# A change to a kernel

A Trainium2 kernel in raw Bass. Each change is traced through the code before it is run; then its result is given, and at the end why.

## The inputs

From the reference program:

~~~python
kernel_name = 'mk_sandwich_d2_jaxref_r8_40e147'
~~~

The reference program's inputs, by name, type and shape:

~~~text
L0_attn_x: float32 [2, 1024, 128]
L0_attn_w: float32 [128]
L0_attn_u: float32 [128]
L0_attn_rk: float32 [128]
L0_attn_rv: float32 [128]
L0_attn_rr: float32 [128]
L0_attn_crk: float32 [128]
L0_attn_crr: float32 [128]
L0_attn_Wk: float32 [128, 128]
L0_attn_Wv: float32 [128, 128]
L0_attn_Wr: float32 [128, 128]
L0_attn_Wck: float32 [512, 128]
L0_attn_Wcv: float32 [128, 512]
L0_attn_Wcr: float32 [128, 128]
L0_attn_ln1_g: float32 [128]
L0_attn_ln1_b: float32 [128]
L0_attn_ln2_g: float32 [128]
L0_attn_ln2_b: float32 [128]
L0_ffn_wf: float32 [128, 128]
L0_ffn_uf: float32 [128, 128]
L0_ffn_bf: float32 [128]
L0_ffn_wi: float32 [128, 128]
L0_ffn_ui: float32 [128, 128]
L0_ffn_bi: float32 [128]
L0_ffn_wc: float32 [128, 128]
L0_ffn_uc: float32 [128, 128]
L0_ffn_bc: float32 [128]
L0_ffn_wo: float32 [128, 128]
L0_ffn_uo: float32 [128, 128]
L0_ffn_bo: float32 [128]
L0_ffn_in_c: float32 [128]
L1_attn_Wq: float32 [128, 128]
L1_attn_bq: float32 [128]
L1_attn_Wk: float32 [128, 128]
L1_attn_bk: float32 [128]
L1_attn_Wv: float32 [128, 128]
L1_attn_bv: float32 [128]
L1_attn_Wo: float32 [128, 128]
L1_attn_bo: float32 [128]
L1_ffn_w_router: float32 [8, 128]
L1_ffn_w_gate: float32 [8, 352, 128]
L1_ffn_w_up: float32 [8, 352, 128]
L1_ffn_w_down: float32 [8, 128, 352]
~~~

## The kernel

This version passes the check below. Parts that the changes do not touch are left out, as marked.

~~~python
from contextlib import ExitStack
import concourse.bass as bass
from concourse import mybir
ALU = mybir.AluOpType
ACT = mybir.ActivationFunctionType
AXX = mybir.AxisListType.X
F32 = mybir.dt.float32
BF16 = mybir.dt.bfloat16
I32 = mybir.dt.int32
U32 = mybir.dt.uint32
B, T, C = 2, 1024, 128
P = 128
NT = B * T // P
TB = T // P
CH = 512
NCH = B * T // CH
QPB = T // CH
TPC = CH // P
H, D = 16, 8
HG = 4
NG = H // HG
E, FI = 8, 352
FIP = 384
NF = FIP // P
LN_EPS = 1e-5
NEG = -1e38
SCALE = float(D) ** -0.5
BLOCKS = ["wk", "wv", "wr", "wcr", "wck0", "wck1", "wck2", "wck3", "wcv0", "wcv1", "wcv2", "wcv3", "ident",
          "wf", "wi", "wc", "uf", "ui", "uc", "wo", "uo", "aq", "aqr", "ak", "akr", "av", "ao", "row0"]
VECS = ["w", "u", "rk", "rv", "rr", "crk", "crr", "g1", "b1", "g2", "b2", "bf", "bi", "bc", "in_c",
        "bq", "bqr", "bk", "bkr"] + [f"n{k}" for k in range(8)]
ROWS = ["bo", "bv", "bao"]
Q_PART = (0, 0, 0, 1, 1, 2)
K_PART = (0, 1, 2, 0, 1, 0)
NP6 = len(Q_PART)
STK = D * NP6
NPT = 8
GROUPS = B * NG
UNITS = TB * HG
MROW = 96
def sandwich_kernel(nc, x_in, wt_in, vec_in, rows_in, cos_in, sin_in, wg_in, wu_in, wd_in, wrt_in, out):
    ctx = ExitStack()
    with ctx:
        def sb(name, shape, dt=F32):
            return ctx.enter_context(nc.sbuf_tensor(name, shape, dt))
        sems = {}
        def S(name):
            if name not in sems:
                sems[name] = ctx.enter_context(nc.semaphore(name))
            return sems[name]
        X = sb("X", [P, NT, C])
        XN = sb("XN", [P, NT, C])
        TM = sb("TM", [P, NT, C])
        CT = sb("CT", [P, B * T])
        XS = sb("XS", [P, B, T + 1])
        WT = sb("WT", [P, len(BLOCKS) * P])
        VEC = sb("VEC", [P, len(VECS)])
        ROW = sb("ROW", [P, len(ROWS) * P])
        OMV = sb("OMV", [P, 8])
        WMA = sb("WMA", [P, 8 * P])
        WMB = sb("WMB", [P, 8 * P])
        COS = sb("COS", [P, T])
        SIN = sb("SIN", [P, T])
        WG = sb("WG", [P, E, FI])
        WU = sb("WU", [P, E, FI])
        WD = sb("WD", [P, E, NF, C])
        WRT = sb("WRT", [P, E])
        ST = sb("ST", [P, NT, 6])
        MV = sb("MV", [P, NT, 2])
        RS = sb("RS", [P, NT])
        RS2 = sb("RS2", [P, NT])
        NV = sb("NV", [P, NT])
        NI = sb("NI", [P, NT], I32)
        ND = sb("ND", [P, NT])
        GB0 = sb("GB0", [P, 4])
        ARENA = sb("ARENA", [P, 96 * 256])
        ps01 = [ctx.enter_context(nc.psum_tensor(f"bank{i}", [P, CH], F32)) for i in range(2)]
        PSP = [ctx.enter_context(nc.psum_tensor(f"banks{2 + 2 * i}", [P, 2 * CH], F32)) for i in range(2)]
        ps67 = [ctx.enter_context(nc.psum_tensor(f"bank{6 + i}", [P, CH], F32)) for i in range(2)]
        PS = [p[:, :] for p in PSP]
        bank = [ps01[0][:, :], ps01[1][:, :], PSP[0][:, 0:CH], PSP[0][:, CH:], PSP[1][:, 0:CH], PSP[1][:, CH:],
                ps67[0][:, :], ps67[1][:, :]]
        def blk(name):
            k = BLOCKS.index(name)
            return WT[:, k * P:(k + 1) * P]
        def vec(name):
            k = VECS.index(name)
            return VEC[:, k:k + 1]
        def row(name):
            k = ROWS.index(name)
            return ROW[:, k * P:(k + 1) * P]
        ident = blk("ident")
        def arena(kib, n, dt=F32):
            v = ARENA[:, kib * 256:kib * 256 + n]
            return v
        Kc = [arena(0 + 4 * b, T) for b in range(B)]
        Vc = [arena(8 + 4 * b, T) for b in range(B)]
        SR = [arena(16 + 4 * b, T) for b in range(B)]
        DD = [arena(24 + 4 * b, T) for b in range(B)]
        EA = [arena(32 + 4 * b, T) for b in range(B)]
        EB = [arena(40 + 4 * b, T) for b in range(B)]
        MM = [arena(48 + 5 * b, T + 1) for b in range(B)]
        SS = [arena(58 + 5 * b, T + 1) for b in range(B)]
        AA = [arena(68 + 5 * b, T + 1) for b in range(B)]
        SG = [arena(78 + 4 * b, T) for b in range(B)]
        RL = [arena(86 + 2 * k, CH) for k in range(4)]
        KC = [arena(2 * k, CH) for k in range(8)]
        SCR = [arena(24 + 2 * k, CH) for k in range(2)]
        OUT1 = arena(32, B * T).rearrange("p (i c) -> p i c", c=C)
        FG = [arena(0 + 2 * k, CH) for k in range(4)]
        IGT = [arena(8 + 2 * k, CH) for k in range(4)]
        GG = [arena(16 + 2 * k, CH) for k in range(4)]
        CST = [arena(24 + 4 * k, T) for k in range(2)]
        HH = arena(40, B * T).rearrange("p (i c) -> p i c", c=C)
        VS = ARENA[:, 0:32 * 256].rearrange("p (i h e) -> p i h e", h=H, e=32)
        PT = [arena(32 + 4 * k, T) for k in range(NPT)]
        RT1 = [arena(48 + 2 * k, CH) for k in range(2)]
        RT2 = [arena(52 + 2 * k, CH) for k in range(2)]
        PARTS = [ARENA[:, (56 + 3 * k) * 256:(59 + 3 * k) * 256].bitcast(BF16).rearrange("p (s t) -> p s t", s=3)
                 for k in range(2)]
        QS = ARENA[:, 64 * 256:80 * 256].bitcast(BF16).rearrange("p (s h t) -> p s h t", s=2, h=HG)
        KS = ARENA[:, 80 * 256:96 * 256].bitcast(BF16).rearrange("p (s h t) -> p s h t", s=2, h=HG)
        OT = XN
        OE = XS[:, :, :].rearrange("p b t -> p (b t)")[:, 0:T]
        IDB = sb("IDB", [P, P], BF16)
        MX = sb("MX", [P, HG * TB, QPB])
        MQ = sb("MQ", [P, HG * TB])
        MR = sb("MR", [P, HG * TB])
        M3 = sb("M3", [P, 3, HG * TB], BF16)
        M3T = sb("M3T", [3 * HG * TB, P], BF16)
        RDEN = sb("RDEN", [P, QPB, TPC, HG])
        QD = nc.dram_tensor("q_stacks", (P, NP6, B * T), BF16, kind="Internal").ap()
        KD = nc.dram_tensor("k_stacks", (P, NP6, B * T), BF16, kind="Internal").ap()
        SL = [arena(0 + 2 * k, FI) for k in range(2)]
        HB = [arena(4 + 2 * k, FIP) for k in range(2)]
        HT = [arena(8 + 2 * k, FIP) for k in range(2)]
        YO = arena(12, B * T).rearrange("p (i c) -> p i c", c=C)
        LG = sb("LG", [P, NT, E])
        TOP = sb("TOP", [P, NT, 8])
        TIX = sb("TIX", [P, NT, 8], U32)
        TIF = sb("TIF", [P, NT, 2])
        W12 = sb("W12", [P, NT, 2])
        CMB = sb("CMB", [P, NT, E])
        CM2 = sb("CM2", [P, NT, E])
        def side_work(g):
            at = [[] for _ in range(UNITS)]
            if g + 1 < GROUPS:
                todo = [("scores", g + 1, j, qt, kk) for j in range(HG) for qt in range(TB) for kk in range(QPB)]
                last = 26
                for k, op in enumerate(todo):
                    at[k * last // len(todo)].append(op)
                at[29].append(("maxima", g + 1))
            if g >= 1:
                at[9].append(("output", g - 1, 0))
                at[10].append(("output", g - 1, 1))
            return at
        FIRST_SIDE = [("scores", 0, j, qt, kk) for j in range(HG) for qt in range(TB) for kk in range(QPB)]
        FIRST_SIDE += [("maxima", 0)]
        LAST_SIDE = [("output", GROUPS - 1, 0), ("output", GROUPS - 1, 1)]
# ... lines 160 to 163 left out
            def __init__(self, eng, name):
                self.eng, self.sem, self.n = eng, S(name), 0
            def __call__(self, ins):
                ins.then_inc(self.sem, 1)
                self.n += 1
            def sync(self):
                self.eng.wait_ge(self.sem, self.n)
        @block.sync
        def _(sp):
            xv = x_in.rearrange("b (i p) c -> b p i c", p=P)
            n0 = BLOCKS.index("wf") * P
            sp.dma_start(X[:, 0:TB, :], xv[0]).then_inc(S("x_loaded0"), 16)
            sp.dma_start(VEC[:, :], vec_in).then_inc(S("vec_loaded"), 16)
            sp.dma_start(WT[:, 0:n0], wt_in[:, 0:n0]).then_inc(S("w1_loaded"), 16)
            sp.dma_start(X[:, TB:NT, :], xv[1]).then_inc(S("x_loaded1"), 16)
            sp.dma_start(WT[:, n0:], wt_in[:, n0:]).then_inc(S("w2_loaded"), 16)
            sp.dma_start(ROW[:, :], rows_in).then_inc(S("w2_loaded"), 16)
            sp.dma_start(COS[:, :], cos_in).then_inc(S("rope_loaded"), 16)
            sp.dma_start(SIN[:, :], sin_in).then_inc(S("rope_loaded"), 16)
            sp.dma_start(WG[:, :, :], wg_in).then_inc(S("moe_loaded"), 16)
            sp.dma_start(WU[:, :, :], wu_in).then_inc(S("moe_loaded"), 16)
            sp.dma_start(WD[:, :, :, :], wd_in).then_inc(S("moe_loaded"), 16)
            sp.dma_start(WRT[:, :], wrt_in).then_inc(S("moe_loaded"), 16)
            for n in range(2 * NCH):
                c, side = n // 2, n % 2
                sp.wait_ge(S("parts_ready"), n + 1)
                ts = slice(c * CH, (c + 1) * CH)
                src, dst = PARTS[n % 2], (QD, KD)[side]
                at = 0
                for k in (3, 2, 1):
                    if side == 0:
                        s1 = src[:, 3 - k:4 - k, :].to_broadcast([P, k, CH])
                    else:
                        s1 = src[:, 0:k, :]
                    sp.dma_start(dst[:, at:at + k, ts], s1).then_inc(S(f"parts_stored{n % 2}"), 16)
                    at += k
            def load_stacks(g):
                b, h0, slot = g // NG, g % NG * HG, g % 2
                ts = slice(b * T, (b + 1) * T)
                for dst, src in ((QS, QD), (KS, KD)):
                    v = src.rearrange("(h d) s t -> h (d s) t", d=D)[h0:h0 + HG, :, ts].rearrange("h r t -> r h t")
                    sp.dma_start(dst[0:STK, slot, :, :], v).then_inc(S(f"stacks_loaded{slot}"), 16)
            def place_maxima(g):
                sp.wait_ge(S("side_used"), side_at[("maxima", g)] + 1)
                for k in range(3):
                    dst = QS[MROW + k:MROW + k + 1, g % 2, :, :].rearrange("p h (t q) -> p (h t) q", q=P)
                    sp.dma_start(dst, M3T[k * HG * TB:(k + 1) * HG * TB, :]).then_inc(S("maxima_placed"), 16)
            sp.wait_ge(S("stacks_cleared"), 1)
            for k in range(2):
                sp.wait_ge(S(f"parts_stored{k}"), 48 * NCH)
            load_stacks(0)
            load_stacks(1)
            place_maxima(0)
            for g in range(GROUPS):
                if g + 1 < GROUPS:
                    place_maxima(g + 1)
                if g + 2 < GROUPS:
                    sp.wait_ge(S("scores_filled"), UNITS * (g + 1))
                    load_stacks(g + 2)
            ov = out.rearrange("b (i p) c -> b p i c", p=P)
            for b in range(B):
                sp.wait_ge(S(f"x_done{b}"), 1)
                sp.dma_start(ov[b], X[:, b * TB:(b + 1) * TB, :]).then_inc(S("out_stored"), 16)
            sp.wait_ge(S("out_stored"), 32)
        @block.gpsimd
        def _(pool):
            st = Steps(pool, "pool_steps")
            st(pool.memset(XS[:, :, 0:1], 0.0))
            for b in range(B):
                st(pool.memset(MM[b][:, 0:1], NEG))
                st(pool.memset(SS[b][:, 0:1], 1.0))
                last = pool.memset(AA[b][:, 0:1], 0.0)
                if b == B - 1:
                    last.then_inc(S("scan_starts_set"), 1)
                else:
                    st(last)
            pool.wait_ge(S("vec_loaded"), 16)
            pool.wait_ge(S("w1_loaded"), 16)
            for k, name in enumerate(("rk", "rv", "rr", "crr", "crk")):
                st(pool.tensor_scalar(OMV[:, k:k + 1], vec(name), -1.0, 1.0, ALU.mult, ALU.add))
            st.sync()
            for k, name in enumerate(("rk", "rv", "rr", "crr")):
                pool.tensor_scalar(WMA[:, k * P:(k + 1) * P], WT[:, k * P:(k + 1) * P], vec(name), None, ALU.mult)
                pool.tensor_scalar(WMB[:, k * P:(k + 1) * P], WT[:, k * P:(k + 1) * P], OMV[:, k:k + 1], None,
                                   ALU.mult).then_inc(S("mix_scaled"), 1)
            pool.tensor_scalar(WMA[:, 4 * P:8 * P], WT[:, 4 * P:8 * P], vec("crk"), None, ALU.mult)
            pool.tensor_scalar(WMB[:, 4 * P:8 * P], WT[:, 4 * P:8 * P], OMV[:, 4:5], None,
                               ALU.mult).then_inc(S("mix_scaled"), 1)
            pool.wait_ge(S("w1_loaded"), 16)
            pool.tensor_copy(IDB[:, :], ident).then_inc(S("ident_bf16"), 1)
            pool.wait_ge(S("kc_ready"), 4 * NCH)
            st(pool.memset(ARENA[:, 64 * 256:96 * 256], 0.0))
            st.sync()
            pool.memset(KS[MROW:MROW + 3, :, :, :], 1.0).then_inc(S("stacks_cleared"), 1)
            pool.wait_ge(S("stacks_cleared"), 1)
            pool.wait_ge(S("h_filled"), NCH)
            st(pool.memset(ARENA[:, 0:32 * 256], 0.0))
            st.sync()
            pool.memset(VS[:, :, :, D:D + 1], 1.0).then_inc(S("v_cleared"), 1)
        @block.vector
        def _(dve):
            st = Steps(dve, "dve_steps")
            def stats(tiles, src):
                for i in tiles:
                    st(dve.bn_stats(ST[:, i, :], src(i)))
                st.sync()
                for i in tiles:
                    st(dve.bn_aggr(MV[:, i, :], ST[:, i, :]))
                st.sync()
            def rsqrt(dst, var, tiles):
                lo, hi = tiles[0], tiles[-1] + 1
                v, g, d, y = NV[:, lo:hi], NI[:, lo:hi], ND[:, lo:hi], dst[:, lo:hi]
# ... lines 276 to 288 left out
            def var_of(tiles):
                return MV[:, tiles[0]:tiles[-1] + 1, 1]
            def scaled(tiles, dst, src, r, sem=None):
                for i in tiles:
                    ins = dve.tensor_scalar(dst(i), src(i), MV[:, i, 0:1], r[:, i:i + 1], ALU.subtract, ALU.mult)
                    if sem and i == tiles[-1]:
                        ins.then_inc(S(sem), 1)
                    else:
                        st(ins)
            def tm(i):
                return TM[:, i, :]
            def xt(i):
                return X[:, i, :]
            def add_ln(b, src, nxt):
                tiles = range(b * TB, (b + 1) * TB)
                stats(tiles, src)
                rsqrt(RS, var_of(tiles), tiles)
                scaled(tiles, tm, src, RS)
                st.sync()
                ins = dve.tensor_tensor(X[:, tiles[0]:tiles[-1] + 1, :], X[:, tiles[0]:tiles[-1] + 1, :],
                                        TM[:, tiles[0]:tiles[-1] + 1, :], ALU.add)
                if nxt is None:
                    ins.then_inc(S(f"x_done{b}"), 1)
                    return
                st(ins)
                st.sync()
                stats(tiles, xt)
                rsqrt(RS, var_of(tiles), tiles)
                scaled(tiles, tm, xt, RS, nxt)
# ... lines 318 to 381 left out
            def mix_out(c):
                dve.wait_ge(S("cr_sigmoid"), c + 1)
                dve.wait_ge(S("vc_ready"), c + 1)
                o = OUT1[:, c * TPC:(c + 1) * TPC, :]
                dve.tensor_tensor(o, SCR[c % 2].rearrange("p (i c) -> p i c", c=C),
                                  bank[4 + c % 2][:, :].rearrange("p (i c) -> p i c", c=C), ALU.mult)\
                   .then_inc(S("vc_used"), 1)
                dve.wait_ge(S("vc_used"), c + 1)
                st(dve.tensor_tensor(o, o, XN[:, c * TPC:(c + 1) * TPC, :], ALU.add))
# ... lines 391 to 443 left out
            def side(op):
# ... lines 445 to 468 left out
                else:
# ... lines 470 to 476 left out
                    dve.tensor_tensor(dst, v[:, :, :, 0:D], RDEN[:, half, :, :].unsqueeze(3).to_broadcast([P, TPC, HG, D]),
                                      ALU.mult).then_inc(S("side_used"), 1)
            for op in FIRST_SIDE:
                side(op)
# ... lines 481 to 489 left out
            for b in range(B):
# ... lines 491 to 500 left out
                st(dve.tensor_copy(TIF[:, ts, :], TIX[:, ts, 0:2]))
                dve.tensor_tensor(W12[:, ts, 1], TOP[:, ts, 1], TOP[:, ts, 0], ALU.subtract)\
                   .then_inc(S("logit_gap"), 1)
                dve.wait_ge(S("gap_exp"), b + 1)
                st(dve.tensor_scalar(W12[:, ts, 0], W12[:, ts, 1], 1.0, None, ALU.add))
                st.sync()
                st(dve.reciprocal(W12[:, ts, 0], W12[:, ts, 0]))
                st.sync()
                st(dve.tensor_tensor(W12[:, ts, 1], W12[:, ts, 1], W12[:, ts, 0], ALU.mult))
                n0 = VECS.index("n0")
                for k, dst in ((0, CMB), (1, CM2)):
                    num = VEC[:, n0:n0 + E].unsqueeze(1).to_broadcast([P, TB, E])
                    st(dve.tensor_tensor(dst[:, ts, :], num, TIF[:, ts, k:k + 1].to_broadcast([P, TB, E]),
                                         ALU.is_equal))
                    st.sync()
                    st(dve.tensor_tensor(dst[:, ts, :], dst[:, ts, :],
                                         W12[:, ts, k:k + 1].to_broadcast([P, TB, E]), ALU.mult))
                st.sync()
                st(dve.tensor_tensor(CMB[:, ts, :], CMB[:, ts, :], CM2[:, ts, :], ALU.add))
            st.sync()
            for k in range(2):
                st(dve.memset(HB[k][:, FI:FIP], 0.0))
            for s in range(NT * E + 2):
                if s < NT * E:
                    i, e = s // E, s % E
                    dve.wait_ge(S("silu_done"), s + 1)
                    dve.wait_ge(S("up_filled"), s + 1)
                    if s >= 2:
                        dve.wait_ge(S("h_turned"), s - 1)
                    dve.scalar_tensor_tensor(out=HB[s % 2][:, 0:FI], in0=SL[s % 2], scalar=CMB[:, i, e:e + 1],
                                             in1=bank[2 + s % 2][:, 0:FI], op0=ALU.mult, op1=ALU.mult)\
                       .then_inc(S("hidden_ready"), 1)
                if s >= E + 1 and (s - 1) % E == 0:
                    i = (s - 1) // E - 1
                    dve.wait_ge(S("down_done"), E * (i + 1))
                    dve.tensor_copy(YO[:, i, :], bank[6 + i % 2][:, 0:P]).then_inc(S("tile_copied"), 1)
                    if (i + 1) % TB == 0:
                        dve.wait_ge(S("tile_copied"), i + 1)
                        add_ln(i // TB, lambda i: YO[:, i, :], None)
        @block.scalar
        def _(act):
            for c in range(NCH):
# ... lines 543 to 546 left out
                act.activation(XS[:, b, 1 + q * CH:1 + (q + 1) * CH], bank[c][:, :], ACT.Identity,
                               bias=vec("b1"), scale=vec("g1")).then_inc(S("xa_evacuated"), 1)
            for n in range(12):
                b, kind, q = n // 6, n % 6 // 2, n % 2
# ... lines 551 to 554 left out
            for b in range(B):
                act.wait_ge(S(f"d_ready{b}"), 1)
                act.activation(EA[b], EA[b], ACT.Exp)
                act.activation(EB[b], EB[b], ACT.Exp, scale=-1.0).then_inc(S(f"ab_exp{b}"), 1)
            for b in range(B):
                act.wait_ge(S(f"s_ready{b}"), 1)
# ... lines 561 to 625 left out
            for u in range(GROUPS * UNITS + 1):
                g = u // UNITS
                if u < GROUPS * UNITS:
# ... lines 629 to 631 left out
                    for q in range(1):
                        act.activation(PT[u % NPT], PS[u % 2], ACT.Exp, scale=SCALE).then_inc(S("exp_done"), 1)
                if (u % UNITS == 4 and g >= 1) or u == GROUPS * UNITS:
                    act.wait_ge(S("av_steps"), TB * g)
# ... lines 636 to 640 left out
            for c in range(NCH):
                act.wait_ge(S("o_transposed"), c + 1)
                act.activation(CT[:, c * CH:(c + 1) * CH], bank[c][:, :], ACT.Identity).then_inc(S("ot_evacuated"), 1)
            for c in range(NCH):
                act.wait_ge(S("m_transposed"), c + 1)
                act.activation(CT[:, c * CH:(c + 1) * CH], bank[c][:, :], ACT.Identity).then_inc(S("m_evacuated"), 1)
            for b in range(B):
                act.wait_ge(S("logit_gap"), b + 1)
                ts = slice(b * TB, (b + 1) * TB)
                act.activation(W12[:, ts, 1], W12[:, ts, 1], ACT.Exp).then_inc(S("gap_exp"), 1)
            for s in range(NT * E + 1):
                if s < NT * E:
                    act.wait_ge(S("gate_filled"), s + 1)
                    if s >= 2:
                        act.wait_ge(S("hidden_ready"), s - 1)
                    act.activation(SL[s % 2], bank[s % 2][:, 0:FI], ACT.Silu).then_inc(S("silu_done"), 1)
                if s >= 1:
                    act.wait_ge(S("h_turned"), s)
                    if s >= 3:
                        act.wait_ge(S("down_done"), s - 2)
                    act.activation(HT[(s - 1) % 2], bank[4 + (s - 1) % 2][:, 0:FIP], ACT.Identity)\
                       .then_inc(S("ht_ready"), 1)
        @block.tensor
        def _(pe):
            def transposes(src, c, dst, sem):
                for j in range(TPC):
                    ins = pe.transpose(dst[:, j * P:(j + 1) * P], src(c * TPC + j), ident)
                ins.then_inc(S(sem), 1)
            def tm(i):
                return TM[:, i, :]
            pe.wait_ge(S("w1_loaded"), 16)
            n = 0
            for b in range(B):
# ... lines 674 to 676 left out
                for kind in range(3):
                    pe.wait_ge(S("mix_scaled"), kind + 1)
                    for q in range(QPB):
                        pe.wait_ge(S("xa_evacuated"), QPB * b + q + 1)
# ... lines 681 to 723 left out
            def kc_out(c):
                pe.wait_ge(S("kc_ready"), 4 * c + 4)
                if c >= 2:
                    pe.wait_ge(S("vc_used"), c - 1)
                for i in range(TPC):
                    for j in range(4):
                        ins = pe.matmul(bank[4 + c % 2][:, i * P:(i + 1) * P], KC[(4 * c + j) % 8][:, i * P:(i + 1) * P],
                                        blk(f"wcv{j}"), start=j == 0, stop=j == 3)
                ins.then_inc(S("vc_ready"), 1)
# ... lines 733 to 773 left out
            def qk_in(c):
                pe.wait_ge(S("a_evacuated"), c + 1)
                for k, name in enumerate(("aq", "aqr", "ak", "akr")):
                    m = 4 * c + k
                    if m >= 8:
                        pe.wait_ge(S("qk_used"), m - 7)
                    pe.matmul(bank[m % 8][:, :], blk(name), CT[:, c * CH:(c + 1) * CH], start=True, stop=True)\
                      .then_inc(S("qk_filled"), 1)
# ... lines 782 to 823 left out
            def scores(u):
                g, kt, j = u // UNITS, u % UNITS // HG, u % HG
                if u % UNITS == 0:
                    pe.wait_ge(S("maxima_placed"), 48 * (g + 1))
                if u >= 2:
                    pe.wait_ge(S("exp_done"), u - 1)
                for q in range(QPB):
                    ins = pe.matmul(PS[u % 2][:, q * CH:(q + 1) * CH], KS[:, g % 2, j, kt * P:(kt + 1) * P],
                                    QS[:, g % 2, j, q * CH:(q + 1) * CH], start=True, stop=True)
                ins.then_inc(S("scores_filled"), 1)
            def weigh(k):
                g, kt = k // TB, k % TB
                pe.wait_ge(S("exp_done"), HG * (k + 1))
                if kt == 0 and g >= 1:
                    pe.wait_ge(S("o_evacuated"), QPB * g)
                for q in range(QPB):
                    for j in range(HG):
                        ins = pe.matmul(bank[6 + q][32 * j:32 * (j + 1), :],
                                        VS[:, g // NG * TB + kt, g % NG * HG + j, :],
                                        PT[(HG * k + j) % NPT][:, q * CH:(q + 1) * CH],
                                        start=kt == 0, stop=kt == TB - 1)
                ins.then_inc(S("av_steps"), 1)
# ... lines 846 to 857 left out
            for op in LAST_SIDE:
                side(op)
            pe.wait_ge(S("side_used"), len(every))
            pe.wait_ge(S("exp_done"), GROUPS * UNITS)
            for c in range(NCH):
# ... lines 863 to 871 left out
            for b in range(B):
                pe.wait_ge(S(f"m_in_ready{b}"), 1)
                for q in range(QPB):
                    transposes(tm, QPB * b + q, bank[QPB * b + q], "m_transposed")
# ... lines 876 to 881 left out
            pe.wait_ge(S("logit_gap"), B)
            for s in range(NT * E + 2):
                if s < NT * E:
                    i, e = s // E, s % E
                    if s >= 2:
                        pe.wait_ge(S("silu_done"), s - 1)
                    pe.matmul(bank[s % 2][:, 0:FI], CT[:, i * P:(i + 1) * P], WG[:, e, :], start=True, stop=True)\
                      .then_inc(S("gate_filled"), 1)
                    if s >= 2:
                        pe.wait_ge(S("hidden_ready"), s - 1)
                    pe.matmul(bank[2 + s % 2][:, 0:FI], CT[:, i * P:(i + 1) * P], WU[:, e, :], start=True, stop=True)\
                      .then_inc(S("up_filled"), 1)
                if 1 <= s <= NT * E:
                    k = s - 1
                    pe.wait_ge(S("hidden_ready"), k + 1)
                    if k >= 2:
                        pe.wait_ge(S("ht_ready"), k - 1)
                    for j in range(NF):
                        ins = pe.transpose(bank[4 + k % 2][:, j * P:(j + 1) * P], HB[k % 2][:, j * P:(j + 1) * P],
                                           ident)
                    ins.then_inc(S("h_turned"), 1)
                if s >= 2:
                    k = s - 2
                    i, e = k // E, k % E
                    pe.wait_ge(S("ht_ready"), k + 1)
                    if e == 0 and i >= 2:
                        pe.wait_ge(S("tile_copied"), i - 1)
                    for j in range(NF):
                        ins = pe.matmul(bank[6 + i % 2][:, 0:P], HT[k % 2][:, j * P:(j + 1) * P], WD[:, e, j, :],
                                        start=e == 0 and j == 0, stop=e == E - 1 and j == NF - 1)
                    ins.then_inc(S("down_done"), 1)
_N_OUT = (B, T, C)
def _laid_out(f):
    import numpy as np
    f = {k: np.asarray(v, np.float32) for k, v in f.items()}
    a, l, n = "L0_attn_", "L0_ffn_", "L1_attn_"
    turn = (np.arange(C) // D) * D + (np.arange(C) % D + D // 2) % D
    w = {"wk": f[a + "Wk"].T, "wv": f[a + "Wv"].T, "wr": f[a + "Wr"].T, "wcr": f[a + "Wcr"].T,
         "wf": f[l + "wf"].T, "wi": f[l + "wi"].T, "wc": f[l + "wc"].T, "uf": f[l + "uf"].T, "ui": f[l + "ui"].T,
         "uc": f[l + "uc"].T, "wo": f[l + "wo"].T, "uo": f[l + "uo"].T, "aq": f[n + "Wq"].T, "aqr": f[n + "Wq"][turn].T,
         "ak": f[n + "Wk"].T, "akr": f[n + "Wk"][turn].T, "av": f[n + "Wv"].T, "ao": f[n + "Wo"].T,
         "ident": np.eye(C, dtype=np.float32)}
    for j in range(4):
        w[f"wck{j}"] = f[a + "Wck"].T[:, j * C:(j + 1) * C]
        w[f"wcv{j}"] = f[a + "Wcv"].T[j * C:(j + 1) * C]
    w["row0"] = np.zeros((C, C), np.float32)
    w["row0"][0] = 1.0
    v = {"w": f[a + "w"], "u": f[a + "u"], "rk": f[a + "rk"], "rv": f[a + "rv"], "rr": f[a + "rr"],
         "crk": f[a + "crk"], "crr": f[a + "crr"], "g1": f[a + "ln1_g"], "b1": f[a + "ln1_b"], "g2": f[a + "ln2_g"],
         "b2": f[a + "ln2_b"], "bf": f[l + "bf"], "bi": f[l + "bi"], "bc": f[l + "bc"], "in_c": f[l + "in_c"],
         "bq": f[n + "bq"], "bqr": f[n + "bq"][turn], "bk": f[n + "bk"], "bkr": f[n + "bk"][turn]}
    v.update({f"n{k}": np.full(C, k, np.float32) for k in range(8)})
    rows = np.zeros((C, len(ROWS) * C), np.float32)
    for k, b in enumerate((f[l + "bo"], f[n + "bv"], f[n + "bo"])):
        rows[0, k * C:(k + 1) * C] = b
    inv = (1.0 / 10000.0 ** (np.arange(0, D, 2, dtype=np.float32) / np.float32(D))).astype(np.float32)
    ang = np.arange(T, dtype=np.float32)[:, None] * inv[None, :]
    ang = np.concatenate([ang, ang], 1).T
    sign = np.where(np.arange(D) < D // 2, -1.0, 1.0).astype(np.float32)[:, None]
    wd = np.zeros((C, E, NF, C), np.float32)
    down = f["L1_ffn_w_down"]
    for j in range(NF):
        part = down[:, :, j * C:(j + 1) * C]
        wd[:part.shape[2], :, j, :] = part.transpose(2, 0, 1)
    return {
        "x": f["L0_attn_x"],
        "wt": np.concatenate([w[k] for k in BLOCKS], 1),
        "vec": np.stack([v[k] for k in VECS], 1),
        "rows": rows,
        "cos": np.tile(np.cos(ang).astype(np.float32), (H, 1)),
        "sin": np.tile((np.sin(ang) * sign).astype(np.float32), (H, 1)),
        "wg": f["L1_ffn_w_gate"].transpose(2, 0, 1),
        "wu": f["L1_ffn_w_up"].transpose(2, 0, 1),
        "wd": wd,
        "wrt": f["L1_ffn_w_router"].T,
    }
def kernel(**inputs):
# ... lines 959 to 963 left out
    for name, a in _laid_out(inputs).items():
        a = np.ascontiguousarray(a)
        arrays[f"in_{name}"] = a
        args.append(nc.dram_tensor(f"in_{name}", a.shape, mybir.dt.from_np(a.dtype), kind="ExternalInput").ap())
    args.append(nc.dram_tensor("out_x", _N_OUT, F32, kind="ExternalOutput").ap())
# ... lines 969 to 972 left out
~~~

## The check

Each version is built for the chip and then run in the instruction-level simulator with its race detector on. The run must end, and the outputs must be finite and agree with the reference within bounds. A version can fail by a data race, a semaphore race, a deadlock, NaN or inf, wrong values, a read of memory that it has not written, or a refusal by the build. The simulator fills memory that was never written with NaN and refuses most reads of bytes that still belong to an earlier tile.

## Change 1, to the kernel above

~~~diff
--- before.py
+++ after.py
@@ -26,9 +26,10 @@
 NEG = -1e38
 SCALE = float(D) ** -0.5
 BLOCKS = ["wk", "wv", "wr", "wcr", "wck0", "wck1", "wck2", "wck3", "wcv0", "wcv1", "wcv2", "wcv3", "ident",
-          "wf", "wi", "wc", "uf", "ui", "uc", "wo", "uo", "aq", "aqr", "ak", "akr", "av", "ao", "row0"]
+          "wf", "wi", "wc", "uf", "ui", "uc", "wo", "uo", "aq", "aqr", "ak", "akr", "av", "ao", "row0",
+          "ones", "tri", "iota", "slots"]
 VECS = ["w", "u", "rk", "rv", "rr", "crk", "crr", "g1", "b1", "g2", "b2", "bf", "bi", "bc", "in_c",
-        "bq", "bqr", "bk", "bkr"] + [f"n{k}" for k in range(8)]
+        "bq", "bqr", "bk", "bkr"]
 ROWS = ["bo", "bv", "bao"]
 Q_PART = (0, 0, 0, 1, 1, 2)
 K_PART = (0, 1, 2, 0, 1, 0)
@@ -37,6 +38,10 @@
 NPT = 8
 GROUPS = B * NG
 UNITS = TB * HG
+NPAIR = 2 * B * T
+NS = (NPAIR + E * (P - 1)) // P
+NSP = 40
+NX = 4
 MROW = 96
 def sandwich_kernel(nc, x_in, wt_in, vec_in, rows_in, cos_in, sin_in, wg_in, wu_in, wd_in, wrt_in, out):
     ctx = ExitStack()
@@ -134,14 +139,37 @@
         SL = [arena(0 + 2 * k, FI) for k in range(2)]
         HB = [arena(4 + 2 * k, FIP) for k in range(2)]
         HT = [arena(8 + 2 * k, FIP) for k in range(2)]
-        YO = arena(12, B * T).rearrange("p (i c) -> p i c", c=C)
-        LG = sb("LG", [P, NT, E])
-        TOP = sb("TOP", [P, NT, 8])
-        TIX = sb("TIX", [P, NT, 8], U32)
-        TIF = sb("TIF", [P, NT, 2])
-        W12 = sb("W12", [P, NT, 2])
-        CMB = sb("CMB", [P, NT, E])
-        CM2 = sb("CM2", [P, NT, E])
+        XG = [ARENA[:, (12 * 256 + k * P):(12 * 256 + (k + 1) * P)] for k in range(NX)]
+        YG = [ARENA[:, (16 * 256 + k * P):(16 * 256 + (k + 1) * P)] for k in range(NX)]
+        XC = [ARENA[:, (14 * 256 + k * P):(14 * 256 + (k + 1) * P)] for k in range(2)]
+        LOH = arena(20, 2 * NT * P).rearrange("p (n q) -> p n q", q=P)
+        HOH = arena(46, 2 * NT * NSP).rearrange("p (n t) -> p n t", t=NSP)
+        HVAL = arena(36, 2 * NT * 2 * NSP).rearrange("p (n t) -> p n t", t=2 * NSP)
+        YK = [arena(52 + 8 * k, B * T // 2 * 2).rearrange("p (i c) -> p i c", c=C) for k in range(2)]
+        LG = arena(84, NT * E).rearrange("p (i e) -> p i e", e=E)
+        TOP = arena(85, NT * 8).rearrange("p (i e) -> p i e", e=8)
+        TIX = arena(86, NT * 8).bitcast(U32).rearrange("p (i e) -> p i e", e=8)
+        TIF = sb("TIF", [P, 2, NT])
+        W12 = sb("W12", [P, 2, NT])
+        CHO = arena(72, 2 * NT * E).rearrange("p (k i e) -> p k i e", i=NT, e=E)
+        CHS = arena(73, NT * E).rearrange("p (i e) -> p i e", e=E)
+        TOT = arena(74, NT * E).rearrange("p (e i) -> p e i", i=NT)
+        CUM = arena(75, NT * E).rearrange("p (e i) -> p e i", i=NT)
+        BASE = arena(76, NT * E).rearrange("p (i e) -> p i e", e=E)
+        PPOS = arena(77, 2 * NT * E).rearrange("p (n e) -> p n e", e=E)
+        EXC = arena(78, NSP * E).rearrange("p (t e) -> p t e", e=E)
+        NE, TE, TEC, OFF = (ARENA[:, 80 * 256 + k * E:80 * 256 + (k + 1) * E] for k in range(4))
+        NEI = ARENA[:, 80 * 256 + 4 * E:80 * 256 + 5 * E].bitcast(I32)
+        small = [ARENA[:, 81 * 256 + k * NSP:81 * 256 + (k + 1) * NSP] for k in range(12)]
+        POS, LOF, HIF = (v[:, 0:2 * NT] for v in small[0:3])
+        POSI, LOI, HII = (v[:, 0:2 * NT].bitcast(I32) for v in small[3:6])
+        PAIR, EMPTY, SLOTW = small[6:9]
+        EXT = small[9]
+        GIX = sb("GIX", [P, NSP], U32)
+        SIX = sb("SIX", [P, NSP], U32)
+        EXI = sb("EXI", [P, NSP], I32)
+        XD = nc.dram_tensor("moe_in", (B * T, C), F32, kind="Internal").ap()
+        YD = nc.dram_tensor("moe_out", (NPAIR + NSP * P, C), F32, kind="Internal").ap()
         def side_work(g):
             at = [[] for _ in range(UNITS)]
             if g + 1 < GROUPS:
@@ -220,6 +248,17 @@
                 if g + 2 < GROUPS:
                     sp.wait_ge(S("scores_filled"), UNITS * (g + 1))
                     load_stacks(g + 2)
+            xd = XD.rearrange("(i p) c -> p i c", p=P)
+            for b in range(B):
+                sp.wait_ge(S(f"m_in_ready{b}"), 1)
+                sp.dma_start(xd[:, b * TB:(b + 1) * TB, :], TM[:, b * TB:(b + 1) * TB, :]).then_inc(S("m_stored"), 16)
+            for k in range(NX):
+                sp.wait_ge(S(f"written{k}"), 16 * len(range(k, NS, NX)))
+            yd = YD[0:NPAIR, :].rearrange("(k i p) c -> k p i c", k=2, p=P)
+            for b in range(B):
+                ts = slice(b * TB, (b + 1) * TB)
+                for k in range(2):
+                    sp.dma_start(YK[k][:, ts, :], yd[k][:, ts, :]).then_inc(S(f"y_loaded{b}"), 16)
             ov = out.rearrange("b (i p) c -> b p i c", p=P)
             for b in range(B):
                 sp.wait_ge(S(f"x_done{b}"), 1)
@@ -260,6 +299,19 @@
             st(pool.memset(ARENA[:, 0:32 * 256], 0.0))
             st.sync()
             pool.memset(VS[:, :, :, D:D + 1], 1.0).then_inc(S("v_cleared"), 1)
+            pool.wait_ge(S("m_stored"), 32)
+            pool.wait_ge(S("slots_ready"), 1)
+            for s in range(NS + NX - 1):
+                if s < NS:
+                    if s >= NX:
+                        pool.wait_ge(S("x_turned"), s - NX + 1)
+                    pool.indirect_dma_start(XG[s % NX], None, XD, bass.IndirectOffsetOnAxis(GIX[:, s:s + 1], 0))\
+                        .then_inc(S(f"gathered{s % NX}"), 16)
+                if s >= NX - 1:
+                    t = s - NX + 1
+                    pool.wait_ge(S("tile_scaled"), t + 1)
+                    pool.indirect_dma_start(YD, bass.IndirectOffsetOnAxis(SIX[:, t:t + 1], 0), YG[t % NX], None)\
+                        .then_inc(S(f"written{t % NX}"), 16)
         @block.vector
         def _(dve):
             st = Steps(dve, "dve_steps")
@@ -498,45 +550,118 @@
                 for i in range(b * TB, (b + 1) * TB):
                     st(dve.max_index(TIX[:, i, :], TOP[:, i, :], LG[:, i, :]))
                 st.sync()
-                st(dve.tensor_copy(TIF[:, ts, :], TIX[:, ts, 0:2]))
-                dve.tensor_tensor(W12[:, ts, 1], TOP[:, ts, 1], TOP[:, ts, 0], ALU.subtract)\
+                st(dve.tensor_copy(TIF[:, :, ts], TIX[:, ts, 0:2].rearrange("p i k -> p k i")))
+                dve.tensor_tensor(W12[:, 1, ts], TOP[:, ts, 1], TOP[:, ts, 0], ALU.subtract)\
                    .then_inc(S("logit_gap"), 1)
+                st.sync()
+                for k in range(2):
+                    st(dve.tensor_tensor(CHO[:, k, ts, :], blk("iota")[:, 0:E].unsqueeze(1).to_broadcast([P, TB, E]),
+                                         TIF[:, k, ts].unsqueeze(2).to_broadcast([P, TB, E]), ALU.is_equal))
+                st.sync()
+                dve.tensor_tensor(CHS[:, ts, :], CHO[:, 0, ts, :], CHO[:, 1, ts, :], ALU.add)\
+                   .then_inc(S("choices_ready"), 1)
+            dve.wait_ge(S("counts_filled"), 1)
+            st(dve.tensor_copy(TOT, bank[3][:, 0:NT * E].rearrange("p (i e) -> p e i", e=E)))
+            for b in range(B):
+                ts = slice(b * TB, (b + 1) * TB)
                 dve.wait_ge(S("gap_exp"), b + 1)
-                st(dve.tensor_scalar(W12[:, ts, 0], W12[:, ts, 1], 1.0, None, ALU.add))
-                st.sync()
-                st(dve.reciprocal(W12[:, ts, 0], W12[:, ts, 0]))
-                st.sync()
-                st(dve.tensor_tensor(W12[:, ts, 1], W12[:, ts, 1], W12[:, ts, 0], ALU.mult))
-                n0 = VECS.index("n0")
-                for k, dst in ((0, CMB), (1, CM2)):
-                    num = VEC[:, n0:n0 + E].unsqueeze(1).to_broadcast([P, TB, E])
-                    st(dve.tensor_tensor(dst[:, ts, :], num, TIF[:, ts, k:k + 1].to_broadcast([P, TB, E]),
-                                         ALU.is_equal))
+                st(dve.tensor_scalar(W12[:, 0, ts], W12[:, 1, ts], 1.0, None, ALU.add))
+            st.sync()
+            st(dve.tensor_tensor_scan(CUM.rearrange("p e i -> p (e i)"), blk("ones"), TOT.rearrange("p e i -> p (e i)"),
+                                      0.0, ALU.mult, ALU.add))
+            st(dve.tensor_reduce(NE, TOT, AXX, ALU.add))
+            st.sync()
+            st(dve.tensor_scalar(NEI, NE, float(P - 1), None, ALU.add))
+            st(dve.tensor_tensor(CUM, CUM, TOT, ALU.subtract))
+            st.sync()
+            st(dve.tensor_scalar(NEI, NEI, P.bit_length() - 1, None, ALU.logical_shift_right))
+            st(dve.reciprocal(W12[:, 0, :], W12[:, 0, :]))
+            st.sync()
+            st(dve.tensor_copy(TE, NEI))
+            st(dve.tensor_tensor(W12[:, 1, :], W12[:, 1, :], W12[:, 0, :], ALU.mult))
+            st.sync()
+            st(dve.tensor_tensor_scan(TEC, blk("ones")[:, 0:E], TE, 0.0, ALU.mult, ALU.add))
+            st.sync()
+            st(dve.tensor_tensor(OFF, TEC, TE, ALU.subtract))
+            st.sync()
+            st(dve.scalar_tensor_tensor(out=OFF, in0=OFF, scalar=float(P), in1=CUM[:, :, 0], op0=ALU.mult,
+                                        op1=ALU.subtract))
+            st.sync()
+            st(dve.tensor_tensor(CUM, CUM, OFF.unsqueeze(2).to_broadcast([P, E, NT]), ALU.add))
+            st(dve.tensor_tensor(EXC, blk("iota")[:, 0:NSP].unsqueeze(2).to_broadcast([P, NSP, E]),
+                                 TEC.unsqueeze(1).to_broadcast([P, NSP, E]), ALU.is_ge))
+            st.sync()
+            st(dve.tensor_tensor(BASE, CUM.rearrange("p e i -> p i e"),
+                                 bank[2][:, 0:NT * E].rearrange("p (i e) -> p i e", e=E), ALU.add))
+            st(dve.tensor_reduce(EXT, EXC, AXX, ALU.add))
+            st.sync()
+            st(dve.tensor_tensor(PPOS.rearrange("p (k i) e -> p k i e", k=2), CHO,
+                                 BASE.unsqueeze(1).to_broadcast([P, 2, NT, E]), ALU.mult))
+            st(dve.tensor_scalar(EXI[:, :], EXT, float(E - 1), None, ALU.min))
+            st.sync()
+            st(dve.tensor_reduce(POS, PPOS, AXX, ALU.add))
+            st.sync()
+            st(dve.tensor_copy(POSI, POS))
+            st.sync()
+            st(dve.tensor_scalar(LOI, POSI, P - 1, None, ALU.bitwise_and))
+            st(dve.tensor_scalar(HII, POSI, P.bit_length() - 1, None, ALU.logical_shift_right))
+            st.sync()
+            st(dve.tensor_copy(HIF, HII))
+            st(dve.tensor_copy(LOF, LOI))
+            st.sync()
+            st(dve.tensor_tensor(HOH, blk("iota")[:, 0:NSP].unsqueeze(1).to_broadcast([P, 2 * NT, NSP]),
+                                 HIF.unsqueeze(2).to_broadcast([P, 2 * NT, NSP]), ALU.is_equal))
+            st.sync()
+            st(dve.tensor_tensor(HVAL[:, :, 0:NSP], HOH,
+                                 blk("slots")[:, NSP:NSP + 2 * NT].unsqueeze(2).to_broadcast([P, 2 * NT, NSP]),
+                                 ALU.mult))
+            st(dve.tensor_tensor(HVAL[:, :, NSP:], HOH,
+                                 W12[:, :, :].rearrange("p k i -> p (k i)").unsqueeze(2).to_broadcast([P, 2 * NT, NSP]),
+                                 ALU.mult))
+            for k in range(4):
+                ns = slice(k * NT // 2, (k + 1) * NT // 2)
+                if k == 0:
                     st.sync()
-                    st(dve.tensor_tensor(dst[:, ts, :], dst[:, ts, :],
-                                         W12[:, ts, k:k + 1].to_broadcast([P, TB, E]), ALU.mult))
-                st.sync()
-                st(dve.tensor_tensor(CMB[:, ts, :], CMB[:, ts, :], CM2[:, ts, :], ALU.add))
-            st.sync()
+                dve.tensor_tensor(LOH[:, ns, :], blk("iota").unsqueeze(1).to_broadcast([P, NT // 2, P]),
+                                  LOF[:, ns].unsqueeze(2).to_broadcast([P, NT // 2, P]), ALU.is_equal)\
+                   .then_inc(S("onehots_ready"), 1)
             for k in range(2):
                 st(dve.memset(HB[k][:, FI:FIP], 0.0))
-            for s in range(NT * E + 2):
-                if s < NT * E:
-                    i, e = s // E, s % E
-                    dve.wait_ge(S("silu_done"), s + 1)
-                    dve.wait_ge(S("up_filled"), s + 1)
+            dve.wait_ge(S("table_filled"), 1)
+            st(dve.tensor_copy(PAIR, bank[4][:, 0:NSP]))
+            st(dve.tensor_copy(SLOTW, bank[4][:, NSP:2 * NSP]))
+            st.sync()
+            st(dve.tensor_scalar(EMPTY, PAIR, 0.0, None, ALU.is_equal))
+            st.sync()
+            st(dve.tensor_tensor(EXT, EMPTY, PAIR, ALU.add))
+            st(dve.tensor_tensor(EMPTY, EMPTY, blk("slots")[:, 0:NSP], ALU.mult))
+            st.sync()
+            st(dve.tensor_scalar(GIX[:, :].bitcast(I32), EXT, -1.0, None, ALU.add))
+            st(dve.scalar_tensor_tensor(out=SIX[:, :].bitcast(I32), in0=PAIR, scalar=-1.0, in1=EMPTY, op0=ALU.add,
+                                        op1=ALU.add))
+            st.sync()
+            dve.tensor_scalar(GIX[:, :].bitcast(I32), GIX[:, :].bitcast(I32), B * T - 1, None, ALU.bitwise_and)\
+               .then_inc(S("slots_ready"), 1)
+            for s in range(NS + 1):
+                if s < NS:
+                    dve.wait_ge(S("x_turned"), s + 1)
                     if s >= 2:
-                        dve.wait_ge(S("h_turned"), s - 1)
-                    dve.scalar_tensor_tensor(out=HB[s % 2][:, 0:FI], in0=SL[s % 2], scalar=CMB[:, i, e:e + 1],
-                                             in1=bank[2 + s % 2][:, 0:FI], op0=ALU.mult, op1=ALU.mult)\
+                        dve.wait_ge(S("up_filled"), s - 1)
+                    dve.tensor_copy(XC[s % 2], bank[s % 2][:, FIP:]).then_inc(S("xc_ready"), 1)
+                if s >= 1:
+                    t = s - 1
+                    dve.wait_ge(S("silu_done"), t + 1)
+                    dve.wait_ge(S("up_filled"), t + 1)
+                    if t >= 2:
+                        dve.wait_ge(S("h_turned"), t - 1)
+                    dve.tensor_tensor(HB[t % 2][:, 0:FI], SL[t % 2], bank[2 + t % 2][:, 0:FI], ALU.mult)\
                        .then_inc(S("hidden_ready"), 1)
-                if s >= E + 1 and (s - 1) % E == 0:
-                    i = (s - 1) // E - 1
-                    dve.wait_ge(S("down_done"), E * (i + 1))
-                    dve.tensor_copy(YO[:, i, :], bank[6 + i % 2][:, 0:P]).then_inc(S("tile_copied"), 1)
-                    if (i + 1) % TB == 0:
-                        dve.wait_ge(S("tile_copied"), i + 1)
-                        add_ln(i // TB, lambda i: YO[:, i, :], None)
+            for b in range(B):
+                ts = slice(b * TB, (b + 1) * TB)
+                dve.wait_ge(S(f"y_loaded{b}"), 32)
+                st(dve.tensor_tensor(YK[0][:, ts, :], YK[0][:, ts, :], YK[1][:, ts, :], ALU.add))
+                st.sync()
+                add_ln(b, lambda i: YK[0][:, i, :], None)
         @block.scalar
         def _(act):
             for c in range(NCH):
@@ -647,19 +772,26 @@
             for b in range(B):
                 act.wait_ge(S("logit_gap"), b + 1)
                 ts = slice(b * TB, (b + 1) * TB)
-                act.activation(W12[:, ts, 1], W12[:, ts, 1], ACT.Exp).then_inc(S("gap_exp"), 1)
-            for s in range(NT * E + 1):
-                if s < NT * E:
+                act.activation(W12[:, 1, ts], W12[:, 1, ts], ACT.Exp).then_inc(S("gap_exp"), 1)
+            for s in range(NS + 2):
+                if s < NS:
                     act.wait_ge(S("gate_filled"), s + 1)
                     if s >= 2:
                         act.wait_ge(S("hidden_ready"), s - 1)
                     act.activation(SL[s % 2], bank[s % 2][:, 0:FI], ACT.Silu).then_inc(S("silu_done"), 1)
-                if s >= 1:
-                    act.wait_ge(S("h_turned"), s)
-                    if s >= 3:
-                        act.wait_ge(S("down_done"), s - 2)
-                    act.activation(HT[(s - 1) % 2], bank[4 + (s - 1) % 2][:, 0:FIP], ACT.Identity)\
-                       .then_inc(S("ht_ready"), 1)
+                if 1 <= s <= NS:
+                    t = s - 1
+                    act.wait_ge(S("h_turned"), t + 1)
+                    if t >= 2:
+                        act.wait_ge(S("down_done"), t - 1)
+                    act.activation(HT[t % 2], bank[4 + t % 2][:, 0:FIP], ACT.Identity).then_inc(S("ht_ready"), 1)
+                if s >= 2:
+                    t = s - 2
+                    act.wait_ge(S("down_done"), t + 1)
+                    if t >= NX:
+                        act.wait_ge(S(f"written{t % NX}"), 16 * (t // NX))
+                    act.activation(YG[t % NX], bank[6 + t % 2][:, 0:P], ACT.Identity,
+                                   scale=SLOTW[:, t:t + 1]).then_inc(S("tile_scaled"), 1)
         @block.tensor
         def _(pe):
             def transposes(src, c, dst, sem):
@@ -879,37 +1011,53 @@
                     ins = pe.matmul(bank[b][:, (i % TB) * E:(i % TB + 1) * E], CT[:, i * P:(i + 1) * P], WRT[:, :],
                                     start=True, stop=True)
                 ins.then_inc(S("router_filled"), 1)
-            pe.wait_ge(S("logit_gap"), B)
-            for s in range(NT * E + 2):
-                if s < NT * E:
-                    i, e = s // E, s % E
-                    if s >= 2:
-                        pe.wait_ge(S("silu_done"), s - 1)
-                    pe.matmul(bank[s % 2][:, 0:FI], CT[:, i * P:(i + 1) * P], WG[:, e, :], start=True, stop=True)\
-                      .then_inc(S("gate_filled"), 1)
+            pe.wait_ge(S("choices_ready"), B)
+            chosen = CHS.rearrange("p i e -> p (i e)")
+            pe.matmul(bank[2][:, 0:NT * E], blk("tri"), chosen, start=True, stop=True)
+            pe.matmul(bank[3][:, 0:NT * E], blk("ones"), chosen, start=True, stop=True).then_inc(S("counts_filled"), 1)
+            for n in range(2 * NT):
+                if n % (NT // 2) == 0:
+                    pe.wait_ge(S("onehots_ready"), n // (NT // 2) + 1)
+                ins = pe.matmul(bank[4][:, 0:2 * NSP], LOH[:, n, :], HVAL[:, n, :], start=n == 0, stop=n == 2 * NT - 1)
+            ins.then_inc(S("table_filled"), 1)
+            def turn_x(t):
+                pe.wait_ge(S(f"gathered{t % NX}"), 16 * (t // NX + 1))
+                if t >= 2:
+                    pe.wait_ge(S("silu_done"), t - 1)
+                pe.transpose(bank[t % 2][:, FIP:], XG[t % NX], ident).then_inc(S("x_turned"), 1)
+            turn_x(0)
+            for s in range(NS + 2):
+                if s < NS:
+                    e = pe.value_load(EXI[0:1, s:s + 1], min_val=0, max_val=E - 1)
+                    pe.wait_ge(S("xc_ready"), s + 1)
+                    pe.matmul(bank[s % 2][:, 0:FI], XC[s % 2], WG[:, :, :].rearrange("p e f -> p (e f)")[:, bass.ds(e * FI, FI)],
+                              start=True, stop=True).then_inc(S("gate_filled"), 1)
                     if s >= 2:
                         pe.wait_ge(S("hidden_ready"), s - 1)
-                    pe.matmul(bank[2 + s % 2][:, 0:FI], CT[:, i * P:(i + 1) * P], WU[:, e, :], start=True, stop=True)\
-                      .then_inc(S("up_filled"), 1)
-                if 1 <= s <= NT * E:
-                    k = s - 1
-                    pe.wait_ge(S("hidden_ready"), k + 1)
-                    if k >= 2:
-                        pe.wait_ge(S("ht_ready"), k - 1)
+                    pe.matmul(bank[2 + s % 2][:, 0:FI], XC[s % 2], WU[:, :, :].rearrange("p e f -> p (e f)")[:, bass.ds(e * FI, FI)],
+                              start=True, stop=True).then_inc(S("up_filled"), 1)
+                    if s + 1 < NS:
+                        turn_x(s + 1)
+                if s >= 2:
+                    t = s - 2
+                    e = pe.value_load(EXI[0:1, t:t + 1], min_val=0, max_val=E - 1)
+                    pe.wait_ge(S("ht_ready"), t + 1)
+                    if t >= 2:
+                        pe.wait_ge(S("tile_scaled"), t - 1)
                     for j in range(NF):
-                        ins = pe.transpose(bank[4 + k % 2][:, j * P:(j + 1) * P], HB[k % 2][:, j * P:(j + 1) * P],
+                        ins = pe.matmul(bank[6 + t % 2][:, 0:P], HT[t % 2][:, j * P:(j + 1) * P],
+                                        WD[:, :, :, :].rearrange("p e j c -> p (e j c)")[:, bass.ds(e * (NF * C) + j * C, C)],
+                                        start=j == 0, stop=j == NF - 1)
+                    ins.then_inc(S("down_done"), 1)
+                if 1 <= s <= NS:
+                    t = s - 1
+                    pe.wait_ge(S("hidden_ready"), t + 1)
+                    if t >= 2:
+                        pe.wait_ge(S("ht_ready"), t - 1)
+                    for j in range(NF):
+                        ins = pe.transpose(bank[4 + t % 2][:, j * P:(j + 1) * P], HB[t % 2][:, j * P:(j + 1) * P],
                                            ident)
                     ins.then_inc(S("h_turned"), 1)
-                if s >= 2:
-                    k = s - 2
-                    i, e = k // E, k % E
-                    pe.wait_ge(S("ht_ready"), k + 1)
-                    if e == 0 and i >= 2:
-                        pe.wait_ge(S("tile_copied"), i - 1)
-                    for j in range(NF):
-                        ins = pe.matmul(bank[6 + i % 2][:, 0:P], HT[k % 2][:, j * P:(j + 1) * P], WD[:, e, j, :],
-                                        start=e == 0 and j == 0, stop=e == E - 1 and j == NF - 1)
-                    ins.then_inc(S("down_done"), 1)
 _N_OUT = (B, T, C)
 def _laid_out(f):
     import numpy as np
@@ -926,11 +1074,17 @@
         w[f"wcv{j}"] = f[a + "Wcv"].T[j * C:(j + 1) * C]
     w["row0"] = np.zeros((C, C), np.float32)
     w["row0"][0] = 1.0
+    w["ones"] = np.ones((C, C), np.float32)
+    w["tri"] = np.triu(np.ones((C, C), np.float32), 1)
+    w["iota"] = np.tile(np.arange(C, dtype=np.float32), (C, 1))
+    part, pair = np.arange(P)[:, None], np.arange(2 * NT)[None]
+    w["slots"] = np.zeros((C, C), np.float32)
+    w["slots"][:, 0:NSP] = 1 + NPAIR + np.arange(NSP)[None] * P + part
+    w["slots"][:, NSP:NSP + 2 * NT] = 1 + pair * P + part
     v = {"w": f[a + "w"], "u": f[a + "u"], "rk": f[a + "rk"], "rv": f[a + "rv"], "rr": f[a + "rr"],
          "crk": f[a + "crk"], "crr": f[a + "crr"], "g1": f[a + "ln1_g"], "b1": f[a + "ln1_b"], "g2": f[a + "ln2_g"],
          "b2": f[a + "ln2_b"], "bf": f[l + "bf"], "bi": f[l + "bi"], "bc": f[l + "bc"], "in_c": f[l + "in_c"],
          "bq": f[n + "bq"], "bqr": f[n + "bq"][turn], "bk": f[n + "bk"], "bkr": f[n + "bk"][turn]}
-    v.update({f"n{k}": np.full(C, k, np.float32) for k in range(8)})
     rows = np.zeros((C, len(ROWS) * C), np.float32)
     for k, b in enumerate((f[l + "bo"], f[n + "bv"], f[n + "bo"])):
         rows[0, k * C:(k + 1) * C] = b
~~~

### Trace

1. The hunks in order.
- `BLOCKS` gains `ones`, `tri`, `iota`, `slots`; `VECS` loses `n0..n7`.
- Constants: `NPAIR` = 4096, `NS` = (4096 + 1016) // 128 = 39, `NSP` = 40, `NX` = 4.
- Arena views `XG`, `XC`, `YG`, `LOH`, `HVAL`, `HOH`, `YK`, routing vectors; SBUF `GIX`, `SIX`, `EXI`; DRAM `XD`, `YD`.
- Sync: `TM` to `XD` (`m_stored`), waits on `written{k}`, loads `YK` (`y_loaded{b}`).
- Pool: indirect gathers (`gathered{k}`) and scatters (`written{k}`).
- Vector: routing tables from banks 2, 3, 4; `XC` copies out of banks 0/1; hidden product; final sum.
- Scalar: Silu, `HT` copy, scaled copy to `YG` (`tile_scaled`).
- Tensor: count matmuls, table matmuls, `turn_x`, expert matmuls at register offsets.
- Host: four new blocks.

2. Do the arena views overlap? In KiB: `XG` 12 to 14, `XC` 14 to 15, `YG` 16 to 18, `LOH` 4096 floats at 20 to 36, `HVAL` 2560 floats at 36 to 46, `HOH` 46 to 51, `YK` 52 to 68, `CHO` through `EXC` 72 to 79.25, `small` 480 floats at 81 to 82.9, `LG` 84. All are disjoint. `WT` grows 2 KiB, small tensors shrink about 2.5 KiB and grow 0.5 KiB.

3. Is `HVAL` finished before the table matmuls? Both `HVAL` writes are under `st`, and `if k == 0: st.sync()` precedes the first `onehots_ready` increment, on which the tensor engine waits at n = 0. `PAIR` and `SLOTW` are copied after `wait_ge(S("table_filled"), 1)`. The chain is ordered.

4. Banks 2, 3, 4 in the routing phase: `TOT` is copied from bank 3 after `counts_filled` ≥ 1, which follows both matmuls; the Trainium skill, "TensorE: Matmul & The Clock Gate", states that matmuls complete in program order, so bank 2 is covered too. `BASE` reads bank 2 before syncs that precede `slots_ready`; the first up matmul waits on `xc_ready` ≥ 1, which lies behind `x_turned`, `gathered0` and `slots_ready`. That chain closes the overwrite. The earlier readers of the router banks are in lines left out.

5. Banks 0/1 now hold two things: gate output in columns 0 to 351, transposed tokens in columns 384 to 511. Can Silu's read meet the transpose? `turn_x(t)` waits `silu_done` ≥ t − 1. For t = 2: ≥ 1, Silu of tile 0 has left bank 0. For t = 38: ≥ 37, tile 36 done. The copy `XC[0]` for s = 2 waits `x_turned` ≥ 3, behind that Silu, and `up_filled` ≥ 1 for the last reader of `XC[0]`. Gate matmul s waits `xc_ready` ≥ s + 1, and Silu s waits `gate_filled` ≥ s + 1. Bank 0 passes transpose, copy, matmul, Silu in a chain.

6. Is there a cycle? Tensor trip s issues gate s, up s, `turn_x(s + 1)`, down s − 2, transposes s − 1. Pool trip s' issues gather s', then scatter s' − 3 after `tile_scaled` ≥ s' − 2. At s = 0, `turn_x(1)` needs gather 1, which has no wait. At s = 3, `turn_x(4)` needs gather 4, behind scatter 0 and `tile_scaled` ≥ 1; down 0 was issued at s = 2, and the scalar trip 2 runs Silu 2, `HT` 1 (`h_turned` ≥ 2, tensor trip 2), then `YG` 0. At s = 37, `turn_x(38)` needs gather 38, behind scatter 34, from down 34 at s = 36. The scalar wait `written0` ≥ 16 at t = 4 needs scatter 0 only. Every wait points to an earlier trip.

7. DMA counts. `written0..2` receive 10 scatters (160), `written3` 9 (144), equal to `16 * len(range(k, NS, NX))`. Scatter 4 needs `tile_scaled` ≥ 5, behind `written0` ≥ 16, so one DMA per semaphore is in flight. Gather 4 waits `x_turned` ≥ 1, behind `gathered0` ≥ 16. `m_stored` ≥ 32 and `y_loaded{b}` ≥ 32 are full totals. No wait can be met by a neighbour's increments.

8. Indices. An empty slot gives `SIX` = 0 − 1 + 1 + 4096 + 128t + p, unique and below 9216 rows; `GIX` = 0. A filled slot gives pair − 1 below 4096, masked by 2047 to the token. All 4096 pair rows of `YD` are scattered before the load. `TEC[7]` is at most 39 tiles, and `EXI` is clamped to 7.

9. `GIX`, `SIX`, `EXI` as reads. The gathers wait on `slots_ready`, attached to the last `GIX` write and behind a sync covering `SIX`. `EXI` is written by `tensor_scalar(EXI[:, :], EXT, ...)` and covered by the next `st.sync()`, well before `onehots_ready`. `pe.value_load(EXI[0:1, s:s + 1], ...)` stands after `pe.wait_ge(S("onehots_ready"), 4)` and `gathered0` ≥ 16 in the tensor stream, so the write is behind it. `SLOTW` for the scalar scale is ordered through `slots_ready`, gather, `down_done`.

10. Neighbours on the vector engine. `EXT` is rewritten by `tensor_tensor(EXT, EMPTY, PAIR, ALU.add)` long after its read. That line reads `EMPTY`, and the next, `tensor_tensor(EMPTY, EMPTY, blk("slots")..., ALU.mult)`, overwrites it with no `st.sync()` between: a write after a read on one engine. The Trainium skill, "VectorE: DVE Perf Modes", warns about unsynchronised read-after-write on this engine; for write-after-read it does not say. The queue is FIFO and both stream 40 columns in step, so the values should hold; a report from the detector remains possible. The `HB` pad memsets are covered by the sync after the `PAIR` copies. The scan and `tensor_reduce(NE, ...)` follow the sync that covers `TOT`.

11. Operand legality. `value_load` is issued 78 times on the tensor engine, 39 for gate/up and 39 for down, each a fresh register value in raw Bass with no release shown. How many registers the sequencer has, the Trainium skill does not say. The dynamic offset sits on the moving operand, in the free dimension. Bitwise and shift operations have int32 on both sides; `NEI`, `EXI`, `GIX` take float inputs through arithmetic operations. `BASE` has one PSUM input. Matmul widths are 128, 80, 352 columns, each inside one bank. `tensor_tensor(PPOS..., CHO, BASE...)` uses three free dimensions. None of the printed operands breaks a stated rule, yet the 78 loads are an open build cost.

12. Values. `OFF` = 128·(tiles before e) − `CUM[:, :, 0]`, cancelling the scan's carry across experts; `BASE` adds the strict-triangle prefix from bank 2, so positions are unique. The weight is applied after the down projection, which is linear.

13. Weighing. No fault certain on the printed lines was found: waits are acyclic, semaphore totals match, banks are chained. The open risks, in order met: a build refusal over 78 register loads or a dynamic matmul operand, then the `EMPTY` write-after-read. The riskiest new access is the transpose into banks 0/1 beside the Silu read, closed by `pe.wait_ge(S("silu_done"), t - 1)`. The forecast is a pass, with a build refusal the nearest alternative.

Verdict before the run: it passes the check (chance of passing: 50 in 100).

### Result

The version passed the check.

## Why change 1 passed

A near version failed with a data race:

~~~text
PsumBankConflict: PSUM bank conflict (core 0): PE WRITE(bank6) and the earlier Activation READ(bank6) both use PSUM bank 6, partitions 0-31, and nothing orders them: the earlier instruction is Activation instruction #490 and engine PE is only synchronized with Activation instructions through #489.
Prior Instruction I-4696 : ACT Activation wait:S[written3]>=128 out=[dt.float32@ARENA_set+4480:[[24576, 128], [1, 128]]] in=[dt.float32@bank6_set+128:[[512, 128], [1, 128]], 0, dt.float32@ARENA_set+21091:[[24576, 128], [1, 1]], 0] func=ActivationFunctionType.Identity  update:S[tile_scaled]++1
[cut]
~~~

From that version to this one (the hunks that bear on the fault; one other is left out):

~~~diff
--- before.py
+++ after.py
@@ -648,5 +648,5 @@
                     if s >= 2:
                         dve.wait_ge(S("up_filled"), s - 1)
-                    dve.tensor_copy(XC[s % 2], bank[7][:, s % 2 * P:(s % 2 + 1) * P]).then_inc(S("xc_ready"), 1)
+                    dve.tensor_copy(XC[s % 2], bank[s % 2][:, FIP:]).then_inc(S("xc_ready"), 1)
                 if s >= 1:
                     t = s - 1
@@ -791,5 +791,5 @@
                     if t >= NX:
                         act.wait_ge(S(f"written{t % NX}"), 16 * (t // NX))
-                    act.activation(YG[t % NX], bank[6][:, t % 2 * P:(t % 2 + 1) * P], ACT.Identity,
+                    act.activation(YG[t % NX], bank[6 + t % 2][:, 0:P], ACT.Identity,
                                    scale=SLOTW[:, t:t + 1]).then_inc(S("tile_scaled"), 1)
         @block.tensor
@@ -1024,6 +1024,6 @@
                 pe.wait_ge(S(f"gathered{t % NX}"), 16 * (t // NX + 1))
                 if t >= 2:
-                    pe.wait_ge(S("xc_ready"), t - 1)
-                pe.transpose(bank[7][:, t % 2 * P:(t % 2 + 1) * P], XG[t % NX], ident).then_inc(S("x_turned"), 1)
+                    pe.wait_ge(S("silu_done"), t - 1)
+                pe.transpose(bank[t % 2][:, FIP:], XG[t % NX], ident).then_inc(S("x_turned"), 1)
             turn_x(0)
             for s in range(NS + 2):
@@ -1048,5 +1046,5 @@
                         pe.wait_ge(S("tile_scaled"), t - 1)
                     for j in range(NF):
-                        ins = pe.matmul(bank[6][:, t % 2 * P:(t % 2 + 1) * P], HT[t % 2][:, j * P:(j + 1) * P],
+                        ins = pe.matmul(bank[6 + t % 2][:, 0:P], HT[t % 2][:, j * P:(j + 1) * P],
                                         WD[:, :, :, :].rearrange("p e j c -> p (e j c)")[:, bass.ds(e * (NF * C) + j * C, C)],
                                         start=j == 0, stop=j == NF - 1)
~~~

The tightest place is PSUM in the expert loop, where each bank pair serves two tiles in turn. The Trainium skill, "PSUM — Partial Sum Buffer", states that two engines collide on one bank and quadrant even at disjoint columns; the message applies the same rule.

The near version put both down outputs into halves of one bank, `bank[6][:, t % 2 * P:(t % 2 + 1) * P]`. The wait `pe.wait_ge(S("tile_scaled"), t - 1)` covers the scalar read of tile t − 2, not t − 1. In I-4696, `written3` ≥ 128 gives t // 4 = 8 and t % 4 = 3, so tile 35, reading at `bank6_set+128`. The unordered write is likely the down matmul of tile 36 into columns 0 to 127, which waits for `tile_scaled` ≥ 35, that is tile 34.

Here `bank[6 + t % 2][:, 0:P]` alternates banks, so tile t − 2 is the bank's last reader and the same wait closes it; the kernel before the change alternated banks 6 and 7 likewise, behind `tile_copied`. That takes bank 7 from the token transposes, which move to `bank[t % 2][:, FIP:]`, guarded by `pe.wait_ge(S("silu_done"), t - 1)` in `turn_x`. The chip is not run.

The trace in hindsight. One sentence is too wide: step 6 ends with "Every wait points to an earlier trip", yet gate s waits for `xc_ready` ≥ s + 1 from the vector trip of the same number, and scalar trip 2 waits for `h_turned` ≥ 2 from tensor trip 2; the order inside the trips still leaves no cycle. Step 5 rightly chained transpose, copy, matmul and Silu on banks 0/1, where the token transposes now lie. The trace never tested banks 6/7, where the near version failed: step 13 says "banks are chained" without tracing `bank[6 + t % 2]` against `tile_scaled` ≥ t − 1, so the closing line went unnamed. The pass settles two doubts for the check: the build accepts the 78 `value_load` calls and register offsets (step 11), and the detector does not report the `EMPTY` write after a read (step 10). On the chip both are not run. Step 4 left the router banks' earlier readers to left-out lines.

To carry over. Where a PSUM output is double-buffered between a matmul and another engine's read, check that the two slots lie in different banks, since a wait on tile t − 2 does not cover the reader of tile t − 1 in the other half of the same bank. Trace every bank pair of the loop, including those that look unchanged.
